# A change to a kernel

A Trainium2 kernel in raw Bass. Each change is traced through the code before it is run; then its result is given, and at the end why.

## The inputs

From the reference program:

~~~python
kernel_name = 'mk_seq_postln_d1_jaxref_r4_d7de12'
~~~

The reference program's inputs, by name, type and shape:

~~~text
L0_attn_x: float32 [1, 2048, 1024]
L0_attn_Wqkv: float32 [1024, 768]
L0_attn_bqkv: float32 [768]
L0_attn_Wo: float32 [256, 1024]
L0_attn_bo: float32 [1024]
L0_ffn_gate_qweight: int32 [128, 2752]
L0_ffn_gate_scales: float32 [8, 2752]
L0_ffn_gate_qzeros: int32 [8, 344]
L0_ffn_gate_g_idx: int32 [1024]
L0_ffn_up_qweight: int32 [128, 2752]
L0_ffn_up_scales: float32 [8, 2752]
L0_ffn_up_qzeros: int32 [8, 344]
L0_ffn_up_g_idx: int32 [1024]
L0_ffn_down_qweight: int32 [344, 1024]
L0_ffn_down_scales: float32 [21, 1024]
L0_ffn_down_qzeros: int32 [21, 128]
L0_ffn_down_g_idx: int32 [2752]
~~~

## The kernel

This version passes the check below. Parts that the changes do not touch are left out, as marked.

~~~python
import numpy as np
import concourse.bass as bass
from concourse import mybir
from concourse.alu_op_type import AluOpType as ALU
ACT = mybir.ActivationFunctionType
F32 = mybir.dt.float32
F32R = mybir.dt.float32r
BF16 = mybir.dt.bfloat16
I32 = mybir.dt.int32
AX_X = mybir.AxisListType.X
P = 128
BANK = 512
TOKENS, HID, HEAD, INTER = 2048, 1024, 256, 2752
PACK, BITS = 8, 4
EPS = 1e-5
CHUNK = 512
CHUNKS = TOKENS // CHUNK
TT = CHUNK // P
KT = HID // P
HT = HEAD // P
NKEY = TOKENS // P
KB = TOKENS // BANK
NH = HID // BANK
HALF = TOKENS // 2
HALVES = TOKENS // HALF
HC = HALF // BANK
HTT = HALF // P
PAIR = 2 * P
PAIRS = -(-INTER // PAIR)
REST = INTER % P
assert 0 < REST <= P // 2 and (INTER - REST) // P % 2
INTER_PAD = PAIRS * PAIR
GROUPS_IN = HID // 128
GROUPS_DOWN = INTER // 128
BLOCKS = PAIRS + 1
ROW_IN = PAIR + PAIR // 2
ROW_DOWN = HID + HID // 2
QUAD = 4
UNIT = QUAD * PAIR
assert UNIT == HID and QUAD * ROW_IN == ROW_DOWN
SBUF_FIRST = 16512
class Map:
    def __init__(self, nc, at):
        self.nc, self.at = nc, at
    def put(self, name, shape, dtype):
        t = self.nc.alloc_sbuf_tensor_at(name, shape, dtype, offset=self.at)
        self.at += -(-int(np.prod(shape[1:])) * (2 if dtype == BF16 else 4) // 32) * 32
        assert self.at <= self.nc.sbuf_usable_end, (name, self.at)
        return t
class Steps:
    def __init__(self, eng, sem, value):
        self.eng, self.sem, self.value = eng, sem, value
    def mark(self, ins):
        ins.then_inc(self.sem, 1)
        self.value = self.value + 1
    def wait(self):
        self.eng.wait_ge(self.sem, self.value)
def wait_apart(eng, keep, sem, value):
    value = value if isinstance(value, int) else eng.to_reg(value)
    eng.wait_ge(keep["const"], 3)
    eng.wait_ge(sem, value)
def three_pass(pe, out, lhs, rhs, first, last):
    pe.matmul(out, lhs[0], rhs[0], start=first, stop=False)
    pe.matmul(out, lhs[0], rhs[1], start=False, stop=False)
    return pe.matmul(out, lhs[1], rhs[0], start=False, stop=last)
def phase_qkv(nc, d, ps, keep, sem):
# ... lines 67 to 73 left out
    q_hl = m.put("a_q_hl", [P, 2, HT, CHUNK], F32R)
# ... lines 75 to 89 left out
    k_hi, k_lo, v_hi, v_lo = keep["k_hi"], keep["k_lo"], keep["v_hi"], keep["v_lo"]
# ... lines 91 to 106 left out
    def unpack_zeros(dve, step):
        for n, (name, groups) in enumerate((("gate", GROUPS_IN), ("up", GROUPS_IN), ("down", GROUPS_DOWN))):
# ... lines 109 to 114 left out
            step.mark(ins)
            step.wait()
            dve.tensor_scalar(zbf[name][0:groups, :], znib[0:groups, 0:words, :].rearrange("g w j -> g (w j)"),
                              1.0, None, ALU.add).then_inc(z_done, 1)
# ... lines 119 to 129 left out
    with nc.Block() as block:
        @block.sync
        def _(sp):
            sp.dma_start(bias_col[:, :], d["bias_qk"]).then_inc(bias_in, 16)
            sp.dma_start(bias_v[:, :], d["bias_v"].to_broadcast([P, HEAD])).then_inc(bias_in, 16)
            for k in range(KT):
                sp.dma_start(w_f32[:, k, :], w_src[k]).then_inc(w_in[k], 16)
                sp.dma_start(x_f32[:, k, :], x_src[k][:, 0:CHUNK]).then_inc(x_in[k], 16)
            def chunk(c, fetch):
                if fetch:
                    for k in range(KT):
                        sp.wait_ge(xlo_done, KT * c + k + 1)
                        sp.dma_start(x_f32[:, k, :], x_src[k][:, bass.ts(c + 1, CHUNK)]).then_inc(x_in[k], 16)
                sp.wait_ge(qklo_done, 4 * c + 4 + 2)
                sp.dma_start(q_dst[c], q_hl[:, :, :, :].rearrange("p s h t -> p (s h t)").bitcast(F32)
                             ).then_inc(q_out, 16)
            with sp.Fori(0, CHUNKS - 1) as c:
                chunk(c, True)
            sp.wait_ge(z_done, 3)
            sp.wait_ge(q_out, 16 * CHUNKS)
            sp.dma_start(keep["q_hl"][:, :, :, :].rearrange("p s h t -> p (s h t)").bitcast(F32), q_dst[0]
                         ).then_inc(keep["q_in"], 16)
            chunk(CHUNKS - 1, False)
            sp.wait_ge(q_out, 16 * (CHUNKS + 1))
        @block.gpsimd
        def _(pool):
            for name, groups in (("gate", GROUPS_IN), ("up", GROUPS_IN), ("down", GROUPS_DOWN)):
                pool.dma_start(zp[name][0:groups, :], d["zeros_" + name]).then_inc(tab_in, 16)
                pool.dma_start(g_idx[name][:, :], d["g_idx_" + name]).then_inc(tab_in, 16)
            for name in ("gate", "up"):
                tab = d["table_" + name].rearrange("(g b) w -> g b w", b=BLOCKS)
                src = d["scales_" + name].rearrange("g (b n) -> g b n", n=PAIR)
                pool.dma_start(tab[:, 0:PAIRS, 0:PAIR], src).then_inc(tab_out, 16)
                pool.dma_start(tab[:, PAIRS:BLOCKS, 0:PAIR], src[:, 0:1, :]).then_inc(tab_out, 16)
            pool.dma_start(d["table_down"][:, 0:HID], d["scales_down"]).then_inc(tab_out, 16)
            pool.memset(keep["ident"][:, :], 0.0).then_inc(keep["const"], 1)
            pool.memset(keep["minus_half"][:, :], -0.5).then_inc(keep["const"], 1)
            pool.wait_ge(keep["const"], 2)
            pool.affine_select(out=keep["ident"][:, :], in_=keep["ident"][:, :], compare_op=ALU.not_equal, fill=1.0,
                               base=0, pattern=[[-1, P]], channel_multiplier=1).then_inc(keep["const"], 1)
            for n, name in enumerate(("gate", "up")):
                pool.wait_ge(z_done, n + 1)
                tab = d["table_" + name].rearrange("(g b) w -> g b w", b=BLOCKS)
                src = zbf[name][0:GROUPS_IN, :].bitcast(F32).rearrange("g (b n) -> g b n", n=PAIR // 2)
                pool.dma_start(tab[:, 0:PAIRS, PAIR:ROW_IN], src).then_inc(tab_out, 16)
                pool.dma_start(tab[:, PAIRS:BLOCKS, PAIR:ROW_IN], src[:, 0:1, :]).then_inc(tab_out, 16)
            pool.wait_ge(z_done, 3)
            pool.dma_start(d["table_down"][:, HID:ROW_DOWN], zbf["down"][0:GROUPS_DOWN, 0:HID].bitcast(F32)
                           ).then_inc(tab_out, 16)
            pool.wait_ge(tab_out, 16 * 10)
        @block.scalar
        def _(act):
            for k in range(KT):
                act.wait_ge(w_in[k], 16)
                act.activation(w_hi[:, k, :], w_f32[:, k, :], ACT.Copy).then_inc(whi_done, 1)
                act.wait_ge(x_in[k], 16)
                act.activation(x_hi[:, k, :], x_f32[:, k, :], ACT.Copy).then_inc(xhi_done, 1)
            act.wait_ge(bias_in, 32)
            def chunk(c, fetch):
                for f in range(4):
                    act.wait_ge(qk_ready, 4 * c + f + 1)
                    if f < HT:
                        act.wait_ge(q_out, 16 * c + 16)
                        out = q_hl[:, 0, f, :]
                    else:
                        out = k_hi[:, f - HT, bass.ts(c, CHUNK)]
                    act.activation(out, ps[:, f, :], ACT.Identity, bias=bias_col[:, f:f + 1]).then_inc(qkhi_done, 1)
                if fetch:
                    for k in range(KT):
                        act.wait_ge(x_in[k], 16 * c + 32)
                        if k < KT - 1:
                            act.wait_ge(x_used, (KT - 1) * c + k + 1)
                        else:
                            act.wait_ge(v_ready, TT * c + TT)
                        act.activation(x_hi[:, k, :], x_f32[:, k, :], ACT.Copy).then_inc(xhi_done, 1)
                for t in range(TT):
                    act.wait_ge(v_done, TT * c + TT + t + 1)
                    act.activation(v_hi[:, bass.ds(c * TT + t, 1), :].rearrange("p a h -> p (a h)"),
                                   v_f32[:, t, :], ACT.Copy).then_inc(vhi_done, 1)
            act.sem_inc(q_out, 16)
            with act.Fori(0, CHUNKS - 1) as c:
                chunk(c, True)
            chunk(CHUNKS - 1, False)
        @block.vector
        def _(dve):
# ... lines 215 to 228 left out
            dve.wait_ge(bias_in, 32)
            def chunk(c, fetch):
                for f in range(4):
                    dve.wait_ge(qkhi_done, 4 * c + f + 1)
                    if f < HT:
                        hi, lo = q_hl[:, 0, f, :], q_hl[:, 1, f, :]
                    else:
                        hi, lo = (t[:, f - HT, bass.ts(c, CHUNK)] for t in (k_hi, k_lo))
                    dve.scalar_tensor_tensor(out=lo, in0=ps[:, f, :], scalar=bias_col[:, f:f + 1], in1=hi.bitcast(F32),
                                             op0=ALU.add, op1=ALU.subtract).then_inc(qklo_done, 1)
                if fetch:
                    for k in range(KT):
                        dve.wait_ge(xhi_done, KT * (c + 1) + k + 1)
                        dve.tensor_tensor(x_lo[:, k, :], x_f32[:, k, :], x_hi[:, k, :].bitcast(F32), ALU.subtract
                                          ).then_inc(xlo_done, 1)
                for t in range(TT):
                    dve.wait_ge(v_ready, TT * c + t + 1)
                    dve.wait_ge(vlo_done, TT * c + t + 1)
                    dve.tensor_tensor(v_f32[:, t, :], ps[:, 4 + t, 0:HEAD], bias_v[:, :], ALU.add).then_inc(v_done, 1)
                for t in range(TT):
                    dve.wait_ge(vhi_done, TT * c + t + 1)
                    tile = bass.ds(c * TT + t, 1)
                    dve.tensor_tensor(v_lo[:, tile, :].rearrange("p a h -> p (a h)"), v_f32[:, t, :],
                                      v_hi[:, tile, :].rearrange("p a h -> p (a h)").bitcast(F32), ALU.subtract
                                      ).then_inc(vlo_done, 1)
# ... lines 254 to 258 left out
        def _(pe):
            with pe.Fori(0, CHUNKS) as c:
                for k in range(KT):
                    pe.wait_ge(wlo_done, k + 1)
                    pe.wait_ge(xlo_done, KT * c + k + 1)
                    for f in range(4):
                        if k == 0:
                            pe.wait_ge(qklo_done, 4 * c + f + 1)
                        col = slice(f * P, (f + 1) * P)
                        mm = three_pass(pe, ps[:, f, :], (w_hi[:, k, col], w_lo[:, k, col]),
                                        (x_hi[:, k, :], x_lo[:, k, :]), k == 0, k == KT - 1)
                        if k == KT - 1:
                            mm.then_inc(qk_ready, 1)
                for k in range(KT):
                    for t in range(TT):
                        if k == 0:
                            pe.wait_ge(v_done, TT * c + t + 1)
                        tok, col = slice(t * P, (t + 1) * P), slice(2 * HEAD, 3 * HEAD)
                        mm = three_pass(pe, ps[:, 4 + t, 0:HEAD], (x_hi[:, k, tok], x_lo[:, k, tok]),
                                        (w_hi[:, k, col], w_lo[:, k, col]), k == 0, k == KT - 1)
                        if k == KT - 1 and t < TT - 1:
                            mm.then_inc(v_ready, 1)
                    mm.then_inc(x_used if k < KT - 1 else v_ready, 1)
def layer_norm_steps(dve, keep, x, stats, mv, step, var_done):
    for h in range(NH):
        ins = dve.bn_stats(stats[:, h, :], x[:, h * BANK:(h + 1) * BANK])
    step.mark(ins)
    wait_apart(dve, keep, step.sem, step.value)
    dve.bn_aggr(mv, stats[:, :, :].rearrange("p h s -> p (h s)")).then_inc(var_done, 1)
def rstd_steps(pool, mv, var_eps, rstd, neg_mean, minus_half, step, done):
    step.mark(pool.tensor_scalar(var_eps, mv[:, 1:2], EPS, None, ALU.add))
    step.mark(pool.tensor_scalar(neg_mean, mv[:, 0:1], -1.0, None, ALU.mult))
    step.wait()
    step.mark(pool.tensor_tensor(out=rstd, in0=var_eps, in1=minus_half, op=ALU.pow))
    step.wait()
    pool.tensor_tensor(out=neg_mean, in0=neg_mean, in1=rstd, op=ALU.mult).then_inc(done, 1)
def phase_attention(nc, d, ps, keep, sem, feed):
    m = Map(nc, keep["end_q"])
    wo_hi, wo_lo = m.put("b_wo_hi", [P, HT, HID], F32R), m.put("b_wo_lo", [P, HT, HID], F32R)
    bo = m.put("b_bo", [P, HID], F32)
    wo_f32 = Map(nc, m.at).put("b_wo_f32", [P, HT, HID], F32)
    prob = m.put("b_prob", [P, TT, TOKENS], F32)
    RING = 4
    pt_hi, pt_lo = m.put("b_pt_hi", [P, RING, CHUNK], F32R), m.put("b_pt_lo", [P, RING, CHUNK], F32R)
    x = m.put("b_x", [P, TT, HID], F32)
    o_hi, o_lo = m.put("b_o_hi", [P, HT, CHUNK], F32R), m.put("b_o_lo", [P, HT, CHUNK], F32R)
    neg_max, neg_bias = m.put("b_neg_max", [P, TT], F32), m.put("b_neg_bias", [P, TT], F32)
    row_sum, row_inv = m.put("b_row_sum", [P, TT], F32), m.put("b_row_inv", [P, TT], F32)
    stats = m.put("b_stats", [P, TT, NH, 6], F32)
    mv, var_eps, rstd = m.put("b_mv", [P, TT, 2], F32), m.put("b_var_eps", [P, TT], F32), m.put("b_rstd", [P, TT], F32)
    neg_mean = m.put("b_neg_mean", [P, TT], F32)
    assert m.at <= feed.start_b
    k_hi, k_lo, v_hi, v_lo = keep["k_hi"], keep["k_lo"], keep["v_hi"], keep["v_lo"]
    q_hl, q_in = keep["q_hl"], keep["q_in"]
    scale = float(HEAD) ** -0.5
    wo_in = sem("b_wo_in")
    x_in = [sem(f"b_x_in{t}") for t in range(TT)]
    x1_out = feed.x1_out
    wohi_done, wolo_done = sem("b_wohi_done"), sem("b_wolo_done")
    scores_ready = sem("b_scores_ready")
    bias_ready, exp_done = sem("b_bias_ready"), sem("b_exp_done")
    pt_ready, pthi_done, ptlo_done, pv_done = (sem(n) for n in ("b_pt_ready", "b_pthi_done", "b_ptlo_done", "b_pv_done"))
    o_ready, ohi_done, olo_done = sem("b_o_ready"), sem("b_ohi_done"), sem("b_olo_done")
    proj_ready = sem("b_proj_ready")
    proj_added = sem("b_proj_added")
    bo_added, var_done, rstd_done, x1_done = (sem(n) for n in ("b_bo_added", "b_var_done", "b_rstd_done", "b_x1_done"))
    step_sem, eps_sem = sem("b_step"), sem("b_eps_step")
    x_tiles = d["x"].rearrange("(n p) h -> n p h", p=P)
    x1_tiles = d["x1_scratch"].rearrange("(n p) h -> n p h", p=P)
    def pt_bank(k):
        return (4, 5, 0)[k % 3]
    with nc.Block() as block:
        @block.sync
        def _(sp):
            sp.dma_start(wo_f32[:, :, :], d["Wo"].rearrange("(h p) n -> p h n", p=P)).then_inc(wo_in, 16)
            sp.dma_start(bo[:, :], d["bo"].to_broadcast([P, HID])).then_inc(wo_in, 16)
            for t in range(TT):
                sp.sem_inc(x1_out[t], 16)
            sp.dma_start(feed.shift[:, :], d["shift"]).then_inc(feed.shift_in, 16)
            for w in range(2):
                feed.load_in(sp, w, 0)
            for t in range(2):
                feed.load_dn(sp, t, 0)
            def chunk(c):
                for t in range(TT):
                    sp.wait_ge(x1_out[t], 16 * c + 16)
                    sp.dma_start(x[:, t, :], x_tiles[c * TT + t]).then_inc(x_in[t], 16)
                for t in range(TT):
                    sp.wait_ge(x1_done, TT * c + t + 1)
                    sp.dma_start(x1_tiles[c * TT + t], x[:, t, :]).then_inc(x1_out[t], 16)
            with sp.Fori(0, CHUNKS - 1) as c:
                chunk(c)
            for t in range(2):
                feed.load_ring(sp, 0, t)
            chunk(CHUNKS - 1)
        @block.gpsimd
        def _(pool):
            rows = Steps(pool, feed.row_step, 0)
            feed.first_rows(pool, rows)
            rows.wait()
            for u in (GA, GB):
                feed.gather(pool, u)
            pool.wait_ge(wo_in, 32)
            with pool.Fori(0, CHUNKS) as c:
                for t in range(TT):
                    pool.wait_ge(x_in[t], 16 * c + 16)
                    pool.tensor_tensor(out=x[:, t, :], in0=x[:, t, :], in1=bo[:, :], op=ALU.add).then_inc(bo_added, 1)
                step = Steps(pool, eps_sem, 3 * TT * c)
                for t in range(TT):
                    wait_apart(pool, keep, var_done, TT * c + t + 1)
                    rstd_steps(pool, mv[:, t, :], var_eps[:, t:t + 1], rstd[:, t:t + 1], neg_mean[:, t:t + 1],
                               keep["minus_half"][:, 0:1], step, rstd_done)
        @block.scalar
        def _(act):
            act.wait_ge(wo_in, 32)
            for h in range(HT):
                act.activation(wo_hi[:, h, :], wo_f32[:, h, :], ACT.Copy).then_inc(wohi_done, 1)
            def normalise(j, t):
                act.wait_ge(rstd_done, TT * j + t + 1)
                act.activation(x[:, t, :], x[:, t, :], ACT.Identity, scale=rstd[:, t:t + 1], bias=neg_mean[:, t:t + 1]
                               ).then_inc(x1_done, 1)
            def chunk(c, first=False, fetch=True):
                for t in range(TT):
                    act.wait_ge(bias_ready, TT * c + t + 1)
                    bank = KB * (t % 2)
                    act.activation(prob[:, t, :], ps[:, bank:bank + KB, :].rearrange("p b n -> p (b n)"), ACT.Exp,
                                   bias=neg_bias[:, t:t + 1], scale=scale, accum_out=row_sum[:, t:t + 1]
                                   ).then_inc(exp_done, 1)
                if fetch:
                    act.wait_ge(scores_ready, TT * c + TT)
                    act.dma_start(q_hl[:, :, :, :].rearrange("p s h t -> p (s h t)").bitcast(F32),
                                  d["q_scratch"][c + 1]).then_inc(q_in, 16)
                for k in range(NKEY):
                    act.wait_ge(pt_ready, NKEY * c + k + 1)
                    if k >= RING:
                        act.wait_ge(pv_done, (NKEY - 1) * c + k - RING + 1)
                    act.activation(pt_hi[:, k % RING, :], ps[:, pt_bank(k), :], ACT.Copy).then_inc(pthi_done, 1)
                    if not first and 4 <= k < 4 + TT:
                        normalise(c - 1, k - 4)
                for h in range(HT):
                    act.wait_ge(o_ready, c + 1)
                    act.activation(o_hi[:, h, :], ps[:, 6 + h, :], ACT.Copy).then_inc(ohi_done, 1)
            chunk(0, first=True)
            with act.Fori(0, CHUNKS - 2) as i:
                chunk(i + 1)
            chunk(CHUNKS - 1, fetch=False)
            for t in range(TT):
                normalise(CHUNKS - 1, t)
        @block.vector
        def _(dve):
            dve.sem_inc(proj_added, TT)
            for h in range(HT):
                dve.wait_ge(wohi_done, h + 1)
                dve.tensor_tensor(wo_lo[:, h, :], wo_f32[:, h, :], wo_hi[:, h, :].bitcast(F32), ALU.subtract
                                  ).then_inc(wolo_done, 1)
            def low(c, k):
                dve.wait_ge(pthi_done, NKEY * c + k + 1)
                dve.tensor_tensor(pt_lo[:, k % RING, :], ps[:, pt_bank(k), :], pt_hi[:, k % RING, :].bitcast(F32),
                                  ALU.subtract).then_inc(ptlo_done, 1)
            def add(j, t):
                dve.wait_ge(proj_ready, TT * j + t + 1)
                dve.wait_ge(bo_added, TT * j + t + 1)
                bank = NH * (t % 2)
                dve.scalar_tensor_tensor(out=x[:, t, :], in0=ps[:, bank:bank + NH, :].rearrange("p b n -> p (b n)"),
                                         scalar=row_inv[:, t:t + 1], in1=x[:, t, :], op0=ALU.mult, op1=ALU.add
                                         ).then_inc(proj_added, 1)
            def statistics(j, t, step):
                dve.wait_ge(proj_added, TT * j + TT + t + 1)
                layer_norm_steps(dve, keep, x[:, t, :], stats[:, t, :, :], mv[:, t, :], step, var_done)
            def chunk(c, step):
                first = isinstance(c, int)
                for t in range(TT):
                    dve.wait_ge(scores_ready, TT * c + t + 1)
                    bank = KB * (t % 2)
                    step.mark(dve.tensor_reduce(neg_max[:, t:t + 1], ps[:, bank:bank + KB, :].rearrange("p b n -> p (b n)"),
                                                AX_X, ALU.max, negate=True))
                    step.wait()
                    dve.tensor_scalar(neg_bias[:, t:t + 1], neg_max[:, t:t + 1], scale, None, ALU.mult
                                      ).then_inc(bias_ready, 1)
                if not first:
                    for t in range(TT):
                        add(c - 1, t)
                for k in range(NKEY):
                    low(c, k)
                    if not first and 1 <= k < 1 + TT:
                        statistics(c - 1, k - 1, step)
                for h in range(HT):
                    dve.wait_ge(ohi_done, HT * c + h + 1)
                    dve.tensor_tensor(o_lo[:, h, :], ps[:, 6 + h, :], o_hi[:, h, :].bitcast(F32), ALU.subtract
                                      ).then_inc(olo_done, 1)
                step.mark(dve.reciprocal(row_inv[:, :], row_sum[:, :]))
                step.wait()
            chunk(0, Steps(dve, step_sem, 0))
            FIRST, STEPS = TT + 1, 2 * TT + 1
            with dve.Fori(0, CHUNKS - 1) as i:
                chunk(i + 1, Steps(dve, step_sem, STEPS * i + FIRST))
            dve.wait_ge(feed.shift_in, 16)
            for u in (GA, GB):
                feed.unpack(dve, -1, u)
            step = Steps(dve, step_sem, STEPS * (CHUNKS - 1) + FIRST)
            for t in range(TT):
                add(CHUNKS - 1, t)
                statistics(CHUNKS - 1, t, step)
        @block.tensor
        def _(pe):
            def project(j, t):
                if t >= 2:
                    pe.wait_ge(proj_added, TT * j + TT + t - 1)
                for n in range(NH):
                    for h in range(HT):
                        lhs = [o[:, h, t * P:(t + 1) * P] for o in (o_hi, o_lo)]
                        rhs = [w[:, h, n * BANK:(n + 1) * BANK] for w in (wo_hi, wo_lo)]
                        mm = three_pass(pe, ps[:, NH * (t % 2) + n, :], lhs, rhs, h == 0, h == HT - 1)
                mm.then_inc(proj_ready, 1)
            def chunk(c):
                first = isinstance(c, int)
                pe.wait_ge(q_in, 16 * c + 16)
                for t in range(TT):
                    if t == 1 and not first:
                        pe.wait_ge(olo_done, HT * c)
                    if t >= 2:
                        pe.wait_ge(exp_done, TT * c + t - 1)
                    for b in range(KB):
                        for h in range(HT):
                            lhs = [q_hl[:, s, h, t * P:(t + 1) * P] for s in range(2)]
                            rhs = [k[:, h, b * BANK:(b + 1) * BANK] for k in (k_hi, k_lo)]
                            mm = three_pass(pe, ps[:, KB * (t % 2) + b, :], lhs, rhs, h == 0, h == HT - 1)
                    mm.then_inc(scores_ready, 1)
                if not first:
                    pe.wait_ge(exp_done, TT * c + 3)
                    for t in range(TT):
                        project(c - 1, t)
                def turn(k):
                    if k == 0:
                        pe.wait_ge(exp_done, TT * c + TT)
                    if k == 2 and not first:
                        pe.wait_ge(proj_added, TT * c + 3)
                    if k >= 3:
                        pe.wait_ge(ptlo_done, NKEY * c + k - 2)
                    for t in range(TT):
                        tr = pe.transpose(ps[:, pt_bank(k), t * P:(t + 1) * P], prob[:, t, k * P:(k + 1) * P],
                                          keep["ident"][:, :])
                    tr.then_inc(pt_ready, 1)
                for k in range(3):
                    turn(k)
                for k in range(NKEY):
                    pe.wait_ge(ptlo_done, NKEY * c + k + 1)
                    for h in range(HT):
                        lhs = [v[:, k, h * P:(h + 1) * P] for v in (v_hi, v_lo)]
                        rhs = [pt[:, k % RING, :] for pt in (pt_hi, pt_lo)]
                        mm = three_pass(pe, ps[:, 6 + h, :], lhs, rhs, k == 0, k == NKEY - 1)
                    mm.then_inc(pv_done if k < NKEY - 1 else o_ready, 1)
                    if k + 3 < NKEY:
                        turn(k + 3)
            pe.wait_ge(keep["const"], 3)
            chunk(0)
            pe.wait_ge(wolo_done, HT)
            with pe.Fori(0, CHUNKS - 1) as i:
                chunk(i + 1)
            pe.wait_ge(olo_done, HT * CHUNKS)
            for t in range(TT):
                project(CHUNKS - 1, t)
DN0, DN1, GA, GB, UA, UB = range(6)
UNITS = 6
GATES = {GA: (0, 0), GB: (0, 1), UA: (1, 0), UB: (1, 1)}
SZ_SLOT = (1, 2, 0, 1, 2, 0)
SZ_FIRST, SZ_PAIR = (128, 64, 64), (128, 80, 80)
SZ_WITH = (16, 16, 64, 80, 80, 128)
PRO = 4
def unit(g, u):
    return g * UNITS + (PRO + u)
class Feed:
    def __init__(self, nc, d, keep, sem):
        self.d, self.keep = d, keep
# ... lines 533 to 547 left out
        self.shift_in = sem("f_shift_in")
# ... lines 549 to 557 left out
    def load_in(self, sp, w, blk):
        sp.dma_start(self.q_in[:, w, :], self.d[("q_gate", "q_up")[w]][blk]).then_inc(self.qin_in[w], 16)
# ... lines 560 to 568 left out
    def gather(self, pool, u):
        slot = SZ_SLOT[u]
        if u in GATES:
            w, quad = GATES[u]
            table, width = self.d[("table_gate", "table_up")[w]], ROW_IN
            rows = [self.cur_in[:, w, k:k + 1] for k in range(QUAD * quad, QUAD * quad + QUAD)]
        else:
            table, width, rows = self.d["table_down"], ROW_DOWN, [self.cur_dn[:, u:u + 1]]
        for i, row in enumerate(rows):
            pool.indirect_dma_start(out=self.sz[slot][:, i * width:(i + 1) * width], out_offset=None, in_=table,
                                    in_offset=bass.IndirectOffsetOnAxis(ap=row, axis=0)).then_inc(self.sz_in[slot], 16)
    def unpack(self, dve, g, u):
        n, slot, s = unit(g, u), u % 2, SZ_SLOT[u]
        step = Steps(dve, self.unit_step, n * 2)
        val, sz = self.wt[:, slot, :], self.sz[s]
        if not (isinstance(n, int) and n < 2):
            dve.wait_ge(self.wlo_done, n - 1)
        if u in GATES:
            w, quad = GATES[u]
            dve.wait_ge(self.qin_in[w], (g + 1) * 16 + 16)
            for i in range(QUAD):
                ins = dve.tensor_scalar(val.bitcast(I32)[:, i * PAIR:(i + 1) * PAIR], self.q_in[:, w, :],
                                        BITS * (QUAD * quad + i), 15, ALU.logical_shift_right, ALU.bitwise_and)
            ints = val.bitcast(I32).rearrange("p (i n) -> p i n", i=QUAD)
            val = val.rearrange("p (i n) -> p i n", i=QUAD)
            scale = sz.rearrange("p (i w) -> p i w", i=QUAD)[:, :, 0:PAIR]
            zero = sz.bitcast(BF16).rearrange("p (i w) -> p i w", i=QUAD)[:, :, 2 * PAIR:3 * PAIR]
        else:
            dve.wait_ge(self.qdn_in[u], g * 16 + 16)
            ins = dve.tensor_scalar(val.bitcast(I32), self.q_dn[:, u, :], self.shift[:, 0:1], 15,
                                    ALU.logical_shift_right, ALU.bitwise_and)
            ints, scale, zero = val.bitcast(I32), sz[:, 0:HID], sz.bitcast(BF16)[:, 2 * HID:3 * HID]
        step.mark(ins)
        step.wait()
        dve.wait_ge(self.sz_in[s], g * SZ_PAIR[s] + (SZ_FIRST[s] + SZ_WITH[u]))
        step.mark(dve.tensor_tensor(val, ints, zero, ALU.subtract))
        step.wait()
        dve.tensor_tensor(val, val, scale, ALU.mult).then_inc(self.w_made, 1)
def phase_mlp(nc, d, ps, keep, sem, feed):
    m = Map(nc, keep["end_const"])
# ... lines 609 to 614 left out
    mv, var_eps, rstd = m.put("c_mv", [P, HTT, 2], F32), m.put("c_var_eps", [P, HTT], F32), m.put("c_rstd", [P, HTT], F32)
    neg_mean = m.put("c_neg_mean", [P, HTT], F32)
# ... lines 617 to 632 left out
    var_done, rstd_done, x2_done = sem("c_var_done"), sem("c_rstd_done"), sem("c_x2_done")
    BLK = 2 * HC
    DN = HTT * NH
    XT = HTT * 2
# ... lines 637 to 686 left out
        def _(pool):
            def body(h, p, g, last):
                def fetch(u):
                    wait_apart(pool, keep, w_made, unit(g, u) - 2)
                    feed.gather(pool, u)
                step = Steps(pool, row_step, g * 2 + (h + 1))
                for s in (1, 2):
                    pool.wait_ge(sz_in[s], g * SZ_PAIR[s] + SZ_FIRST[s])
                step.mark(pool.tensor_copy(feed.cur_dn[:, :], keep["row_down"][:, bass.ts(p, 2)]))
                step.wait()
                fetch(DN0)
                fetch(DN1)
                wait_apart(pool, keep, sz_in[0], g * SZ_PAIR[0] + SZ_FIRST[0])
                step.mark(pool.tensor_scalar(feed.cur_in[:, :, :], feed.cur_in[:, :, :], 1.0, None, ALU.add))
                step.wait()
                if more(h, last):
                    for u in (GA, GB, UA, UB):
                        fetch(u)
            feed.gather(pool, UA)
            pool.wait_ge(w_made, 1)
            feed.gather(pool, UB)
            for h in halves(pool, body):
                if h < HALVES - 1:
                    for s in range(3):
                        pool.wait_ge(sz_in[s], (h + 1) * PAIRS * SZ_PAIR[s] + SZ_FIRST[s])
                    feed.first_rows(pool, Steps(pool, row_step, 2 * PAIRS * (h + 1) + h + 1))
                step = Steps(pool, eps_step, 3 * HTT * h)
                for t in range(HTT):
                    pool.wait_ge(var_done, HTT * h + t + 1)
                    rstd_steps(pool, mv[:, t, :], var_eps[:, t:t + 1], rstd[:, t:t + 1], neg_mean[:, t:t + 1],
                               keep["minus_half"][:, 0:1], step, rstd_done)
# ... lines 718 to 821 left out
                def add(n):
                    t, b = n // NH, n % NH
                    part = acc[:, t, b * BANK:(b + 1) * BANK]
                    dve.wait_ge(down_ready, g * DN + DN + n + 1)
                    if b == 0:
                        dve.wait_ge(acc_in[t], 16 * (h + 1))
                    bank = (4 * t + b) % 8 if turned else n % 8
                    dve.tensor_tensor(part, ps[:, bank, :], part, ALU.add).then_inc(acc_done, 1)
# ... lines 830 to 894 left out
            def turn(h, k, bank):
                t, quad = k // 2, k % 2
                src = x0_tiles[t] if h == 0 else x_ring[:, t % 2, :]
                if quad == 0:
                    if h == 0 and t >= 2:
                        pe.wait_ge(x0_in[t], 16)
                    else:
                        pe.wait_ge(ring_in[t % 2], 16 * (1 if h == 0 else HTT // 2 * (h - 1) + t // 2 + 2))
                cols = src.rearrange("p (r i) -> p i r", i=PACK)
                for i in range(QUAD):
                    tr = pe.transpose(ps[:, bank, i * P:(i + 1) * P], cols[:, QUAD * quad + i, :], keep["ident"][:, :])
                tr.then_inc(xt_ready, 1)
# ... lines 907 to 966 left out
def x0_bank(k):
    return k if k < 8 else 4 + k % 4
def x_bank(k):
    return (4 * (k // 2) + 2 + k % 2) % 8
def build(nc, d, out):
    d["out"] = out
    sems = {}
    def sem(name):
        sems[name] = nc.alloc_semaphore(name)
        return sems[name]
    d["q_scratch"] = nc.dram_tensor("q_scratch", (CHUNKS, P, 2 * HT * CHUNK), F32).ap()
    d["x1_scratch"] = nc.dram_tensor("x1_scratch", (TOKENS, HID), F32).ap()
    d["table_gate"] = nc.dram_tensor("table_gate", (GROUPS_IN * BLOCKS, ROW_IN), F32).ap()
    d["table_up"] = nc.dram_tensor("table_up", (GROUPS_IN * BLOCKS, ROW_IN), F32).ap()
    d["table_down"] = nc.dram_tensor("table_down", (GROUPS_DOWN, ROW_DOWN), F32).ap()
    m = Map(nc, SBUF_FIRST)
    ident, minus_half = m.put("ident", [P, P], F32), m.put("minus_half", [P, 1], F32)
    keep = {"ident": ident, "minus_half": minus_half, "const": sem("const")}
# ... lines 985 to 988 left out
        keep[name] = m.put(name, [P, HT, TOKENS], F32R)
    for name in ("v_hi", "v_lo"):
        keep[name] = m.put(name, [P, NKEY, HEAD], F32R)
# ... lines 992 to 994 left out
    with nc.psum_tensor("ps", [P, 8, BANK], F32) as ps:
        phase_qkv(nc, d, ps, keep, sem)
        feed = Feed(nc, d, keep, sem)
# ... lines 998 to 1010 left out
def kernel(**inputs):
# ... lines 1012 to 1017 left out
    arrays = {
# ... lines 1019 to 1037 left out
        "shift": np.tile(np.arange(0, 32, BITS, dtype=np.int32), P // PACK).reshape(P, 1),
# ... lines 1039 to 1041 left out
    d = {k: nc.dram_tensor(k, v.shape, mybir.dt.from_np(v.dtype), kind="ExternalInput").ap() for k, v in arrays.items()}
    out = nc.dram_tensor("out", (TOKENS, HID), F32, kind="ExternalOutput").ap()
# ... lines 1044 to 1047 left out
~~~

## The check

Each version is built for the chip and then run in the instruction-level simulator with its race detector on. The run must end, and the outputs must be finite and agree with the reference within bounds. A version can fail by a data race, a semaphore race, a deadlock, NaN or inf, wrong values, a read of memory that it has not written, or a refusal by the build. The simulator fills memory that was never written with NaN and refuses most reads of bytes that still belong to an earlier tile.

## Change 1, to the kernel above

~~~diff
--- before.py
+++ after.py
@@ -19,7 +19,6 @@
 KT = HID // P
 HT = HEAD // P
 NKEY = TOKENS // P
-KB = TOKENS // BANK
 NH = HID // BANK
 HALF = TOKENS // 2
 HALVES = TOKENS // HALF
@@ -296,14 +295,18 @@
     m = Map(nc, keep["end_q"])
     wo_hi, wo_lo = m.put("b_wo_hi", [P, HT, HID], F32R), m.put("b_wo_lo", [P, HT, HID], F32R)
     bo = m.put("b_bo", [P, HID], F32)
+    prob = m.put("b_prob", [P, NKEY, CHUNK], F32)
+    RING = 3
+    pt_hi, pt_lo = m.put("b_pt_hi", [P, RING, CHUNK], F32R), m.put("b_pt_lo", [P, RING, CHUNK], F32R)
+    run_max = m.put("b_run_max", [P, CHUNK], F32)
+    run_sum = m.put("b_run_sum", [P, CHUNK], F32)
+    max_rep = m.put("b_max_rep", [P, TT, P], F32)
+    max_all = m.put("b_max_all", [P, CHUNK], F32)
+    x = m.put("b_x", [P, TT, HID], F32)
     wo_f32 = Map(nc, m.at).put("b_wo_f32", [P, HT, HID], F32)
-    prob = m.put("b_prob", [P, TT, TOKENS], F32)
-    RING = 4
-    pt_hi, pt_lo = m.put("b_pt_hi", [P, RING, CHUNK], F32R), m.put("b_pt_lo", [P, RING, CHUNK], F32R)
-    x = m.put("b_x", [P, TT, HID], F32)
     o_hi, o_lo = m.put("b_o_hi", [P, HT, CHUNK], F32R), m.put("b_o_lo", [P, HT, CHUNK], F32R)
-    neg_max, neg_bias = m.put("b_neg_max", [P, TT], F32), m.put("b_neg_bias", [P, TT], F32)
-    row_sum, row_inv = m.put("b_row_sum", [P, TT], F32), m.put("b_row_inv", [P, TT], F32)
+    row_max, row_inv = m.put("b_row_max", [P, TT], F32), m.put("b_row_inv", [P, TT], F32)
+    ones = m.put("b_ones", [P, 1], F32)
     stats = m.put("b_stats", [P, TT, NH, 6], F32)
     mv, var_eps, rstd = m.put("b_mv", [P, TT, 2], F32), m.put("b_var_eps", [P, TT], F32), m.put("b_rstd", [P, TT], F32)
     neg_mean = m.put("b_neg_mean", [P, TT], F32)
@@ -315,9 +318,15 @@
     x_in = [sem(f"b_x_in{t}") for t in range(TT)]
     x1_out = feed.x1_out
     wohi_done, wolo_done = sem("b_wohi_done"), sem("b_wolo_done")
-    scores_ready = sem("b_scores_ready")
-    bias_ready, exp_done = sem("b_bias_ready"), sem("b_exp_done")
-    pt_ready, pthi_done, ptlo_done, pv_done = (sem(n) for n in ("b_pt_ready", "b_pthi_done", "b_ptlo_done", "b_pv_done"))
+    ones_made = sem("b_ones_made")
+    score_ready, score_kept = sem("b_score_ready"), sem("b_score_kept")
+    max_done = sem("b_max_done")
+    maxt_ready, rep_done = sem("b_maxt_ready"), sem("b_rep_done")
+    spread_ready, spread_kept = sem("b_spread_ready"), sem("b_spread_kept")
+    sub_done, exp_done = sem("b_sub_done"), sem("b_exp_done")
+    pthi_done, ptlo_done, pv_done = sem("b_pthi_done"), sem("b_ptlo_done"), sem("b_pv_done")
+    sum_done = sem("b_sum_done")
+    sum_ready, inv_done = sem("b_sum_ready"), sem("b_inv_done")
     o_ready, ohi_done, olo_done = sem("b_o_ready"), sem("b_ohi_done"), sem("b_olo_done")
     proj_ready = sem("b_proj_ready")
     proj_added = sem("b_proj_added")
@@ -325,8 +334,7 @@
     step_sem, eps_sem = sem("b_step"), sem("b_eps_step")
     x_tiles = d["x"].rearrange("(n p) h -> n p h", p=P)
     x1_tiles = d["x1_scratch"].rearrange("(n p) h -> n p h", p=P)
-    def pt_bank(k):
-        return (4, 5, 0)[k % 3]
+    LATE = 6
     with nc.Block() as block:
         @block.sync
         def _(sp):
@@ -358,66 +366,94 @@
             rows.wait()
             for u in (GA, GB):
                 feed.gather(pool, u)
-            pool.wait_ge(wo_in, 32)
-            with pool.Fori(0, CHUNKS) as c:
+            pool.memset(ones[:, :], 1.0).then_inc(ones_made, 1)
+            def add_bias(c):
                 for t in range(TT):
                     pool.wait_ge(x_in[t], 16 * c + 16)
                     pool.tensor_tensor(out=x[:, t, :], in0=x[:, t, :], in1=bo[:, :], op=ALU.add).then_inc(bo_added, 1)
-                step = Steps(pool, eps_sem, 3 * TT * c)
-                for t in range(TT):
-                    wait_apart(pool, keep, var_done, TT * c + t + 1)
-                    rstd_steps(pool, mv[:, t, :], var_eps[:, t:t + 1], rstd[:, t:t + 1], neg_mean[:, t:t + 1],
-                               keep["minus_half"][:, 0:1], step, rstd_done)
+            def rstd_tile(j, t):
+                wait_apart(pool, keep, var_done, TT * j + t + 1)
+                rstd_steps(pool, mv[:, t, :], var_eps[:, t:t + 1], rstd[:, t:t + 1], neg_mean[:, t:t + 1],
+                           keep["minus_half"][:, 0:1], Steps(pool, eps_sem, 3 * (TT * j + t)), rstd_done)
+            def chunk(c):
+                for k in range(NKEY):
+                    if k == 0:
+                        pool.wait_ge(spread_kept, c + 1)
+                    pool.tensor_tensor(out=prob[:, k, :], in0=prob[:, k, :], in1=max_all[:, :], op=ALU.subtract
+                                       ).then_inc(sub_done, 1)
+                    if not isinstance(c, int) and k >= 7 and k % 2:
+                        if k < 7 + 2 * TT:
+                            rstd_tile(c - 1, (k - 7) // 2)
+                add_bias(c)
+            pool.wait_ge(wo_in, 32)
+            chunk(0)
+            with pool.Fori(0, CHUNKS - 1) as i:
+                chunk(i + 1)
+            for t in range(TT):
+                rstd_tile(CHUNKS - 1, t)
         @block.scalar
         def _(act):
-            act.wait_ge(wo_in, 32)
-            for h in range(HT):
-                act.activation(wo_hi[:, h, :], wo_f32[:, h, :], ACT.Copy).then_inc(wohi_done, 1)
             def normalise(j, t):
                 act.wait_ge(rstd_done, TT * j + t + 1)
                 act.activation(x[:, t, :], x[:, t, :], ACT.Identity, scale=rstd[:, t:t + 1], bias=neg_mean[:, t:t + 1]
                                ).then_inc(x1_done, 1)
-            def chunk(c, first=False, fetch=True):
-                for t in range(TT):
-                    act.wait_ge(bias_ready, TT * c + t + 1)
-                    bank = KB * (t % 2)
-                    act.activation(prob[:, t, :], ps[:, bank:bank + KB, :].rearrange("p b n -> p (b n)"), ACT.Exp,
-                                   bias=neg_bias[:, t:t + 1], scale=scale, accum_out=row_sum[:, t:t + 1]
-                                   ).then_inc(exp_done, 1)
+            def keep_scores(c):
+                for k in range(NKEY):
+                    act.wait_ge(score_ready, NKEY * c + k + 1)
+                    act.wait_ge(sum_done, NKEY * c + k + 1)
+                    act.activation(prob[:, k, :], ps[:, k % 4, :], ACT.Copy).then_inc(score_kept, 1)
+            def soften(c, first=False, fetch=True):
                 if fetch:
-                    act.wait_ge(scores_ready, TT * c + TT)
                     act.dma_start(q_hl[:, :, :, :].rearrange("p s h t -> p (s h t)").bitcast(F32),
                                   d["q_scratch"][c + 1]).then_inc(q_in, 16)
+                act.wait_ge(spread_ready, c + 1)
+                act.activation(max_all[:, :], ps[:, 5, :], ACT.Copy).then_inc(spread_kept, 1)
+                def exp(k):
+                    act.wait_ge(sub_done, NKEY * c + k + 1)
+                    act.activation(prob[:, k, :], prob[:, k, :], ACT.Exp, scale=scale).then_inc(exp_done, 1)
+                exp(0)
                 for k in range(NKEY):
-                    act.wait_ge(pt_ready, NKEY * c + k + 1)
+                    if k + 1 < NKEY:
+                        exp(k + 1)
+                    act.wait_ge(exp_done, NKEY * c + k + 1)
                     if k >= RING:
                         act.wait_ge(pv_done, (NKEY - 1) * c + k - RING + 1)
-                    act.activation(pt_hi[:, k % RING, :], ps[:, pt_bank(k), :], ACT.Copy).then_inc(pthi_done, 1)
-                    if not first and 4 <= k < 4 + TT:
-                        normalise(c - 1, k - 4)
+                    act.activation(pt_hi[:, k % RING, :], prob[:, k, :], ACT.Copy).then_inc(pthi_done, 1)
+                    if not first and k >= 8 and k % 2 == 0 and k < 8 + 2 * TT:
+                        normalise(c - 1, (k - 8) // 2)
                 for h in range(HT):
                     act.wait_ge(o_ready, c + 1)
                     act.activation(o_hi[:, h, :], ps[:, 6 + h, :], ACT.Copy).then_inc(ohi_done, 1)
-            chunk(0, first=True)
+            act.sem_inc(sum_done, NKEY)
+            keep_scores(0)
+            act.wait_ge(wo_in, 32)
+            for h in range(HT):
+                act.activation(wo_hi[:, h, :], wo_f32[:, h, :], ACT.Copy).then_inc(wohi_done, 1)
+            soften(0, first=True)
             with act.Fori(0, CHUNKS - 2) as i:
-                chunk(i + 1)
-            chunk(CHUNKS - 1, fetch=False)
+                keep_scores(i + 1)
+                soften(i + 1)
+            keep_scores(CHUNKS - 1)
+            soften(CHUNKS - 1, fetch=False)
             for t in range(TT):
                 normalise(CHUNKS - 1, t)
         @block.vector
         def _(dve):
-            dve.sem_inc(proj_added, TT)
-            for h in range(HT):
-                dve.wait_ge(wohi_done, h + 1)
-                dve.tensor_tensor(wo_lo[:, h, :], wo_f32[:, h, :], wo_hi[:, h, :].bitcast(F32), ALU.subtract
-                                  ).then_inc(wolo_done, 1)
-            def low(c, k):
-                dve.wait_ge(pthi_done, NKEY * c + k + 1)
-                dve.tensor_tensor(pt_lo[:, k % RING, :], ps[:, pt_bank(k), :], pt_hi[:, k % RING, :].bitcast(F32),
-                                  ALU.subtract).then_inc(ptlo_done, 1)
+            def add_sum(c, k):
+                if k == 0:
+                    ins = dve.tensor_copy(run_sum[:, :], prob[:, k, :])
+                else:
+                    dve.wait_ge(sum_done, NKEY * c + NKEY + k)
+                    ins = dve.tensor_tensor(run_sum[:, :], run_sum[:, :], prob[:, k, :], ALU.add)
+                ins.then_inc(sum_done, 1)
+            def invert(c):
+                dve.wait_ge(sum_ready, c + 1)
+                dve.reciprocal(row_inv[:, :], ps[:, 4, 0:TT]).then_inc(inv_done, 1)
             def add(j, t):
                 dve.wait_ge(proj_ready, TT * j + t + 1)
                 dve.wait_ge(bo_added, TT * j + t + 1)
+                if t == 0:
+                    dve.wait_ge(inv_done, j + 1)
                 bank = NH * (t % 2)
                 dve.scalar_tensor_tensor(out=x[:, t, :], in0=ps[:, bank:bank + NH, :].rearrange("p b n -> p (b n)"),
                                          scalar=row_inv[:, t:t + 1], in1=x[:, t, :], op0=ALU.mult, op1=ALU.add
@@ -425,37 +461,60 @@
             def statistics(j, t, step):
                 dve.wait_ge(proj_added, TT * j + TT + t + 1)
                 layer_norm_steps(dve, keep, x[:, t, :], stats[:, t, :, :], mv[:, t, :], step, var_done)
-            def chunk(c, step):
-                first = isinstance(c, int)
-                for t in range(TT):
-                    dve.wait_ge(scores_ready, TT * c + t + 1)
-                    bank = KB * (t % 2)
-                    step.mark(dve.tensor_reduce(neg_max[:, t:t + 1], ps[:, bank:bank + KB, :].rearrange("p b n -> p (b n)"),
-                                                AX_X, ALU.max, negate=True))
-                    step.wait()
-                    dve.tensor_scalar(neg_bias[:, t:t + 1], neg_max[:, t:t + 1], scale, None, ALU.mult
-                                      ).then_inc(bias_ready, 1)
+            def chunk(c, step, first=False, last=False):
+                for k in range(NKEY):
+                    dve.wait_ge(score_ready, NKEY * c + k + 1)
+                    if k == 0:
+                        ins = dve.tensor_copy(run_max[:, :], ps[:, 0, :])
+                    else:
+                        dve.wait_ge(max_done, NKEY * c + k)
+                        ins = dve.tensor_tensor(run_max[:, :], ps[:, k % 4, :], run_max[:, :], ALU.max)
+                    ins.then_inc(max_done, 1)
+                    if k < LATE and not first:
+                        add_sum(c - 1, NKEY - LATE + k)
+                    if k == 9 and not first:
+                        invert(c - 1)
+                    if last and k in (10, 13):
+                        if k == 10:
+                            dve.wait_ge(feed.shift_in, 16)
+                        feed.unpack(dve, -1, GA if k == 10 else GB)
+                if first:
+                    split_wo()
+                dve.wait_ge(maxt_ready, c + 1)
+                step.mark(dve.tensor_reduce(row_max[:, :], ps[:, 4, :].rearrange("p (t n) -> p t n", t=TT), AX_X, ALU.max))
+                step.wait()
+                dve.tensor_copy(max_rep[:, :, :], row_max[:, :].unsqueeze(2).to_broadcast([P, TT, P])
+                                ).then_inc(rep_done, 1)
                 if not first:
                     for t in range(TT):
                         add(c - 1, t)
                 for k in range(NKEY):
-                    low(c, k)
+                    dve.wait_ge(pthi_done, NKEY * c + k + 1)
+                    dve.tensor_tensor(pt_lo[:, k % RING, :], prob[:, k, :], pt_hi[:, k % RING, :].bitcast(F32),
+                                      ALU.subtract).then_inc(ptlo_done, 1)
+                    if k < NKEY - LATE:
+                        add_sum(c, k)
                     if not first and 1 <= k < 1 + TT:
                         statistics(c - 1, k - 1, step)
                 for h in range(HT):
                     dve.wait_ge(ohi_done, HT * c + h + 1)
                     dve.tensor_tensor(o_lo[:, h, :], ps[:, 6 + h, :], o_hi[:, h, :].bitcast(F32), ALU.subtract
                                       ).then_inc(olo_done, 1)
-                step.mark(dve.reciprocal(row_inv[:, :], row_sum[:, :]))
-                step.wait()
-            chunk(0, Steps(dve, step_sem, 0))
-            FIRST, STEPS = TT + 1, 2 * TT + 1
-            with dve.Fori(0, CHUNKS - 1) as i:
+            def split_wo():
+                for h in range(HT):
+                    dve.wait_ge(wohi_done, h + 1)
+                    dve.tensor_tensor(wo_lo[:, h, :], wo_f32[:, h, :], wo_hi[:, h, :].bitcast(F32), ALU.subtract
+                                      ).then_inc(wolo_done, 1)
+            FIRST, STEPS = 1, 1 + TT
+            dve.sem_inc(proj_added, TT)
+            chunk(0, Steps(dve, step_sem, 0), first=True)
+            with dve.Fori(0, CHUNKS - 2) as i:
                 chunk(i + 1, Steps(dve, step_sem, STEPS * i + FIRST))
-            dve.wait_ge(feed.shift_in, 16)
-            for u in (GA, GB):
-                feed.unpack(dve, -1, u)
-            step = Steps(dve, step_sem, STEPS * (CHUNKS - 1) + FIRST)
+            step = Steps(dve, step_sem, STEPS * (CHUNKS - 2) + FIRST)
+            chunk(CHUNKS - 1, step, last=True)
+            for k in range(NKEY - LATE, NKEY):
+                add_sum(CHUNKS - 1, k)
+            invert(CHUNKS - 1)
             for t in range(TT):
                 add(CHUNKS - 1, t)
                 statistics(CHUNKS - 1, t, step)
@@ -470,37 +529,47 @@
                         rhs = [w[:, h, n * BANK:(n + 1) * BANK] for w in (wo_hi, wo_lo)]
                         mm = three_pass(pe, ps[:, NH * (t % 2) + n, :], lhs, rhs, h == 0, h == HT - 1)
                 mm.then_inc(proj_ready, 1)
-            def chunk(c):
-                first = isinstance(c, int)
+            def total(j):
+                pe.wait_ge(sum_done, NKEY * j + 2 * NKEY)
+                for t in range(TT):
+                    mm = pe.matmul(ps[:, 4, t:t + 1], run_sum[:, t * P:(t + 1) * P], ones[:, :], start=True, stop=True)
+                mm.then_inc(sum_ready, 1)
+            def chunk(c, first=False):
                 pe.wait_ge(q_in, 16 * c + 16)
+                if not first:
+                    pe.wait_ge(proj_added, TT * c)
+                for k in range(NKEY):
+                    if k >= 4:
+                        pe.wait_ge(score_kept, NKEY * c + k - 3)
+                        pe.wait_ge(max_done, NKEY * c + k - 3)
+                    for h in range(HT):
+                        lhs = [t[:, h, k * P:(k + 1) * P] for t in (k_hi, k_lo)]
+                        rhs = [q_hl[:, s, h, :] for s in range(2)]
+                        mm = three_pass(pe, ps[:, k % 4, :], lhs, rhs, h == 0, h == HT - 1)
+                    mm.then_inc(score_ready, 1)
+                    if k == 8 and not first:
+                        total(c - 1)
+                if not first:
+                    pe.wait_ge(olo_done, HT * c)
+                    pe.wait_ge(score_kept, NKEY * c + NKEY - 2)
+                    pe.wait_ge(max_done, NKEY * c + NKEY - 2)
+                    project(c - 1, 0)
+                    pe.wait_ge(inv_done, c)
+                pe.wait_ge(max_done, NKEY * c + NKEY)
                 for t in range(TT):
-                    if t == 1 and not first:
-                        pe.wait_ge(olo_done, HT * c)
-                    if t >= 2:
-                        pe.wait_ge(exp_done, TT * c + t - 1)
-                    for b in range(KB):
-                        for h in range(HT):
-                            lhs = [q_hl[:, s, h, t * P:(t + 1) * P] for s in range(2)]
-                            rhs = [k[:, h, b * BANK:(b + 1) * BANK] for k in (k_hi, k_lo)]
-                            mm = three_pass(pe, ps[:, KB * (t % 2) + b, :], lhs, rhs, h == 0, h == HT - 1)
-                    mm.then_inc(scores_ready, 1)
+                    tr = pe.transpose(ps[:, 4, t * P:(t + 1) * P], run_max[:, t * P:(t + 1) * P], keep["ident"][:, :])
+                tr.then_inc(maxt_ready, 1)
                 if not first:
-                    pe.wait_ge(exp_done, TT * c + 3)
-                    for t in range(TT):
-                        project(c - 1, t)
-                def turn(k):
-                    if k == 0:
-                        pe.wait_ge(exp_done, TT * c + TT)
-                    if k == 2 and not first:
-                        pe.wait_ge(proj_added, TT * c + 3)
-                    if k >= 3:
-                        pe.wait_ge(ptlo_done, NKEY * c + k - 2)
-                    for t in range(TT):
-                        tr = pe.transpose(ps[:, pt_bank(k), t * P:(t + 1) * P], prob[:, t, k * P:(k + 1) * P],
-                                          keep["ident"][:, :])
-                    tr.then_inc(pt_ready, 1)
-                for k in range(3):
-                    turn(k)
+                    pe.wait_ge(score_kept, NKEY * c + NKEY)
+                    project(c - 1, 1)
+                pe.wait_ge(rep_done, c + 1)
+                for t in range(TT):
+                    mm = pe.matmul(ps[:, 5, t * P:(t + 1) * P], max_rep[:, t, :], keep["ident"][:, :],
+                                   start=True, stop=True)
+                mm.then_inc(spread_ready, 1)
+                if not first:
+                    project(c - 1, 2)
+                    project(c - 1, 3)
                 for k in range(NKEY):
                     pe.wait_ge(ptlo_done, NKEY * c + k + 1)
                     for h in range(HT):
@@ -508,16 +577,18 @@
                         rhs = [pt[:, k % RING, :] for pt in (pt_hi, pt_lo)]
                         mm = three_pass(pe, ps[:, 6 + h, :], lhs, rhs, k == 0, k == NKEY - 1)
                     mm.then_inc(pv_done if k < NKEY - 1 else o_ready, 1)
-                    if k + 3 < NKEY:
-                        turn(k + 3)
             pe.wait_ge(keep["const"], 3)
-            chunk(0)
+            chunk(0, first=True)
             pe.wait_ge(wolo_done, HT)
+            pe.wait_ge(ones_made, 1)
             with pe.Fori(0, CHUNKS - 1) as i:
                 chunk(i + 1)
+            pe.wait_ge(proj_added, TT * CHUNKS)
             pe.wait_ge(olo_done, HT * CHUNKS)
             for t in range(TT):
                 project(CHUNKS - 1, t)
+                if t == 0:
+                    total(CHUNKS - 1)
 DN0, DN1, GA, GB, UA, UB = range(6)
 UNITS = 6
 GATES = {GA: (0, 0), GB: (0, 1), UA: (1, 0), UB: (1, 1)}
~~~

### Trace

1. Hunks in order.
 - `KB` is removed.
 - SBUF map of phase B: `prob` becomes [P, NKEY, CHUNK], RING goes 4 to 3. New are `run_max`, `run_sum`, `max_rep`, `max_all`, `row_max`, `ones`. `wo_f32` is placed after `x`.
 - Semaphores: score, max, spread, sub, sum and inv families are added. `pt_bank` goes, `LATE = 6` comes.
 - pool: `ones` memset, in-place subtract of `max_all`, rstd inside the k loop, `add_bias` at the chunk end.
 - act: `keep_scores`, `soften`.
 - dve: running max, running sum, spread of the row max, `add`, `statistics`, late `unpack`.
 - pe: transposed scores in banks 0-3, totals and max transpose in bank 4, spread in bank 5, o in banks 6-7, project in banks 0-3.

2. Space, per partition. Old: wo 16384, bo 4096, prob 32768, pt 2*8192, x 16384, o 8192. New: prob 32768, pt 2*6144, run_max 2048, run_sum 2048, max_rep 2048, max_all 2048, x and o unchanged. Growth is 8192 - 4096 = 4096, with small tiles about equal (four 32-byte tiles to three). The limit is `assert m.at <= feed.start_b`, and `start_b` is unseen. Total cannot be formed against it.

3. `wo_f32` sits at m.at after `x`, 8192 bytes over o_hi, o_lo (8192) exactly, since HT*HID*4 = 8192 and o_hi and o_lo are 4096 each. Does o_hi's first write follow the reads of wo_f32? act writes o_hi after `o_ready`, which needs ptlo_done of every k, and dve issues those after `split_wo`, in order on one queue. The act wait on o_ready chains through pe and ptlo_done, whose increments come from later dve instructions than wo_lo; the dve queue is strict FIFO. No part lies over small tiles, so `ones`, written early, is not hit by the wo DMA. The old placement lay over prob; the new one leaves prob free for scores before wo arrives.

4. Do score matmuls have legal operands? lhs `k_hi[:, h, k*P:...]` is F32R 128 columns, rhs q_hl 512 columns, output one bank. Transposed scores: keys on partitions, queries free. PV takes v[:, k, ...] as lhs and pt[key, query] as rhs, as before. Geometry holds.

5. PE wait values, chunk 0: k=4 waits score_kept >= 1 and max_done >= 1; bank 0 is free. k=15 waits 12. Next chunk k=0..3: banks 0-3 were last read by project adds; `proj_added >= TT*c` with initial TT: at c=1, 4, met by sem_inc at once. For c=1 are banks 0-3 free of chunk 0's score reads (k=12..15)? chunk 0 PE waited max_done>=16 before the max transpose, and PV waited ptlo_done, which needs exp after spread_kept, issued by act after keep_scores. score_kept completions: pool's subtract of prob[15] needs spread_kept only. Act FIFO completion order covers it in time, and PE's later waits on ptlo_done include act's increments. For c=2, proj_added >= 8: initial 4 plus chunk 0's four adds. Good. After the loop TT*4=16: initial 4 plus adds for j=0,1,2, total 16. Good.

6. project(c-1, 0) uses banks 0,1 (NH*0+n); waits score_kept >= 16c+14 and max_done likewise, so k=12,13 are read. project(c-1,1) uses banks 2,3 after kept 16c+16 and max_done 16c+16. project(2) waits proj_added >= 4j+5, the add of t=0. Fine. project(3) waits 4j+6.

7. PE deadlock check: after project(0) PE waits inv_done >= c. dve inverts at k==9 after sum_ready >= c, from total(c-1) at pe k==8. total waits sum_done >= 16(c-1)+32 = 16c+16. sum_done holds initial 16 plus 16c at all adds of chunk c-1: the last six are made at dve k=0..5 of chunk c. dve k=5 needs score_ready 16c+6, given. dve k=9 needs score 10, PE goes on after total at k=8. PE k=8 itself needs score_kept 16c+5 and max 16c+5. act keep_scores k waits sum_done >= 16c+k+1: overwriting prob[k] of chunk c-1 needs sum k, that is 16 + 16(c-1) + k+1 = 16c+k+1. Matches. For k=10..15 the late adds, done at dve k=0..5, each after score_ready k only. No cycle. Does prob[k] also need to be free of dve's pt_lo read and pool? pt_lo read of k precedes add_sum(k) on dve. Good.

8. `add_sum` at k: `sum_done >= 16c+16+k`, previous add complete. For k==0, tensor_copy into run_sum: does the earlier total(c-1) matmul reading run_sum precede? dve passed `sum_ready >= c` in invert at k==9 of that chunk. Good. Chunk 0 is trivial. Does k=0 need a wait on prob[k] written by exp? pthi_done k+1 covers it, since act waits exp_done and then copies.

9. In add_sum k=0 with c: is the WAW with the previous chunk's last add on run_sum ordered? Via PE's total wait on sum_done and back. Good.

10. run_max: tensor_copy k=0 in chunk c writes run_max after PE transposes of chunk c-1 read it. dve waited maxt_ready. Good. WAR against own previous max ops: done.

11. Bank 4: total(c-1) writes columns 0-3; dve's prior read of bank 4 is the tensor_reduce of chunk c-1; dve's step.wait came, then rep_done, and PE waited rep_done. Then max transpose writes after inv_done >= c. Chunk 0: none. Final total(3) follows rep_done too. Good. Bank 5: spread matmul at c writes after act's copy of c-1: ptlo chain. Good.

12. max_rep: rewritten at c; PE's prior read ended, as ordered by later ptlo... dve sees PE via score_ready, a later PE instruction, in program order. max_all: act writes at c; pool's reads of c-1 finished, act waited sub_done 16c. Good. row_max is reduced at c after the earlier tensor_copy on the same engine, read with rep_done → spread_ready → later. Fine.

13. Max semantics: run_max[key partition, query], transpose gives [query partition, keys]. Reduce over n gives row_max[query in tile, t]. max_rep[p, t, n]=row_max[p,t]; matmul lhsT=max_rep, rhs=ident: out[m, n] = sum_p max_rep[p,m]*ident[p,n] = row_max[n]. Correct broadcast. In fp32 the max is slightly inexact at worst; it cancels, as the same max_all is used for the sum and for PV.

14. pool subtract waits: only k==0 waits `spread_kept >= c+1`. Is prob[k] kept by then? spread_kept is incremented by act's copy, issued after all 16 keep_scores on strict-FIFO act; the semaphore fires on completion. Each score_kept copy precedes it. Would the race detector accept same-engine completion order? The original relies on such chains: pthi_done counters in order; the new `act.wait_ge(exp_done...)` is only for same-engine RAW. Moreover, PE's transpose path: spread_ready for c>=1 follows pe wait score_kept >= 16c+16 so it is transitively ordered; for c=0 PE waits score_kept up to 12 only. FIFO covers the remaining four.

15. act exp in place: prob[k] written by pool, sub_done waited. Exp Copy table ordering fine. `pt_hi` at k>=3: pv_done >= 15c+k-2; PV of k-3 complete. k-3 index count: 15c+(k-3)+1. Matches RING 3. For k<3 of chunk c: previous PV all done via o_ready. pt_lo on dve: pthi wait transitively covers. 

16. act q load: `act.dma_start(q_hl...)` for c+1 issued with the `scores_ready` wait removed. Act has passed score_ready >= 16c+16 in keep_scores(c). All q reads done. Good. For c=0 too.

17. `normalise` on x: rstd_done 4j+t+1; pool rstd_tile at k=7,9,11,13. act at k=8,10,12,14: exp(k+1) needs sub_done k+2. Pool at k=7 blocks on var_done, 4(c-1)+1, having issued sub k=7 (sub_done 8). dve statistics(t=0) follows low k=1, needs pthi 2: fine. t=3 at dve k=4. Adds precede low k=0, requiring bo_added (pool add_bias at c-1's end) and proj_ready 2,3. PE project(2), (3) wait on adds. No cycle: rep_done precedes adds; PE project(0) and (1) precede rep wait or are independent. PE project(1) waits score_kept, free.

18. add_bias(c) on pool waits x_in 16c+16; sp loads x of chunk c after x1_out of c-1, which needs x1_done from act normalise(c-1) in chunk c. Pool at the end of chunk c: normalise of chunk c-1 happens at act k=8..14 in c. rstd done before. add of chunk c-1 used x before. No cycle. x in the old kernel overlapped nothing new; first x load for c=0 waits x1_out 16: x lies before wo_f32, disjoint.

19. Same-engine hazards: pool Steps for rstd_tile, 3*(TT*j+t): rstd_steps marks three times per tile (two, then one). Matches. Cross-core pool: per-partition only. dve steps: chunk marks 1 for reduce, statistics TT for c>=1: chunk 0 marks 1, FIRST=1, STEPS 5. Last chunk starts at 5*2+1=11, object continues through statistics(3). Good. stats uses `step.value` with `wait_apart`, so a runtime value goes through to_reg. In the last chunk values are ints; fine.

20. unpack moved to k==10 and 13 of the last chunk: GA's sz gathers are issued early by pool; qin_in loads by sp early. `(g+1)*16+16` with g=-1 is 16. `wlo_done` skipped for n<2: unit(-1,2)= -6+6=0. Steps use unit_step 0. feed.wt memory beyond start_b; earlier unpack only sits in time. While dve is in unpack, PE stalls mildly. Deadlock? sp load_in precedes chunk; no dependency back.

21. ones: memset on pool; total first runs after `ones_made`. F32 matmul moving [P,1] with F32 stationary: both fp32, output [128,1]. Fine. reciprocal reads ps[:, 4, 0:4], giving row_inv per query partition t: run_sum lhsT column m = query. Correct.
 row_inv WAR: invert(c-1) at dve k==9 writes row_inv; adds of c-2 done earlier on dve. add waits inv_done.

22. o banks 6,7: PV at chunk c starts k=0 with start; o_lo of c-1 read, olo_done waited. o_hi written at c after project(c-1): o_ready follows on PE. Good. wo_lo: PE waits wolo_done before chunk 1; split_wo before maxt wait in chunk 0: dve waits wohi_done, act converts after keep_scores(0), which needs PE scores and dve max only. Then fine.

23. PSUM bank conflicts: act and dve both read score bank k%4, each waiting only score_ready: `ps[:, k % 4, :]` by act Copy and by dve max at once. The Trainium skill states that ScalarE-read with VectorE-read on one bank and quadrant raises PSUM_COLLISION, reads against reads included. Is there ordering between them? act k waits score_ready and sum_done; in chunk 0 sum_done is preset, dve waits score_ready and max_done. Nothing orders the two. Does the old kernel order act against dve reads? There dve's max finished before `bias_ready` let act exp; low waited on pthi_done; o_lo waited on ohi_done; phase A uses qkhi_done. The passing code serialises every such pair, here the pair runs free on all 64 score tiles.

24. Weighing. Counts, space growth of 4 KiB (unseen limit) and algebra close. One access pair does not: act and dve read the same score bank on the same semaphore increment with no order. It is met at k=0 of chunk 0, and a bank conflict counts as a data race. The forecast is a bank-conflict race at the first score tile.

Verdict before the run: it fails with a data race (chance of passing: 24 in 100).

### Result

The version failed with a data race.

~~~text
PsumBankConflict: PSUM bank conflict (core 0): Activation READ(ps) and the earlier DVE READ(ps) both use PSUM bank 0, partitions 0-31, and nothing orders them: the earlier instruction is DVE instruction #131 and engine Activation is only synchronized with DVE instructions through #130.
Prior Instruction I-1754 : DVE TensorCopy wait:S[b_score_ready]>=1 out=[dt.float32@b_run_max_943_set:[[512, 128], [1, 512]]] in=[dt.float32@ps_set:[[4096, 128], [1, 512]]]  update:S[b_max_done]++1
Current Instruction I-1243 : ACT Activation wait:S[b_sum_done]>=1 out=[dt.float32@b_prob_940_set:[[8192, 128], [1, 512]]] in=[dt.float32@ps_set:[[4096, 128], [1, 512]], 0, 1, 0] func=ActivationFunctionType.Copy  update:S[b_score_kept]++1
~~~

## Trying a fix

Step 23 found this: ACT I-1243 and DVE I-1754 share PSUM bank 0, with DVE #131 unordered against Activation's #130. An edge per score tile is missing; waiting on `max_done` in `keep_scores` supplies it. Other printed ACT/DVE bank sharing is ordered through `ohi_done`.

~~~diff
--- before.py
+++ after.py
@@ -402,4 +402,5 @@
                     act.wait_ge(score_ready, NKEY * c + k + 1)
                     act.wait_ge(sum_done, NKEY * c + k + 1)
+                    act.wait_ge(max_done, NKEY * c + k + 1)
                     act.activation(prob[:, k, :], ps[:, k % 4, :], ACT.Copy).then_inc(score_kept, 1)
             def soften(c, first=False, fetch=True):
~~~

Each ACT copy now follows the DVE maximum of the same tile, so all 64 pairs are ordered. DVE tile k needs `score_ready`, PE needs only the copy of tile k - 3 - 1, and the late sums precede tile 10, so no cycle forms. The next increment of `max_done` waits for the counted ones. A second race hidden in the long new phase, or one in left-out lines, remains the main risk. Chance of passing: 77 in 100.

The patched version passed the check.

The run confirms the cure: each score bank now has one reader at a time; the patched version was not run on a chip. "Activation's #130" is wrong: #130 is a DVE instruction. Phase A uses `qkhi_done`, not `ohi_done`, and Vector's `add` is ordered against Scalar's score copies in banks 0 to 3 through PE's waits. "PE needs only the copy" is false: it also waits on `max_done`. In the last chunk the copies of tiles 11 to 15 wait behind `unpack`. A Vector wait on `score_kept` would order the two reads too; that was not run.

## Why change 1 failed

The Trainium skill's PSUM page gives the deciding rule: two engines may not access one bank and quadrant at the same time, reads against reads included. Before the change, `bias_ready` put the exp after the max, and `pthi_done` and `ohi_done` put Vector's reads after Scalar's.

A run on a chip could go wrong where the two reads overlap: that page reports such a pair measured to raise PSUM_COLLISION, with the colliding readers mostly getting wrong data. This kernel was not run there.

The trace in hindsight. Step 23 decided it. For later chunks the freedom also holds: at k=10 Scalar waits for the late sum made at Vector's k=0, which does not order Vector's max at k=10.

Step 23's "The passing code serialises every such pair" reaches into phase C lines that are left out. Step 20's "feed.wt memory beyond start_b" also rests on left-out lines. The patched version keeps the phase B map, so its pass settles step 2's unseen limit: the growth of about 4096 bytes fits. It also keeps the placement of `wo_f32`, the in-place subtract and the inv, sum and rep chains, and the checker accepts them there.

To carry over. When a change lets two of TensorE, ScalarE and VectorE access one PSUM bank and quadrant, look for a wait, or a chain of waits, that orders the two accesses; for two readers a shared wait on the producer is not enough, even though both only read.
